# A change to a kernel

A Trainium2 kernel in raw Bass. Each change is traced through the code before it is run; then its result is given, and at the end why.

## The inputs

From the reference program:

~~~python
kernel_name = 'mk_conv_seq_d4_conv_nchw128_r2_38d5db'
~~~

The reference program's inputs, by name, type and shape:

~~~text
x: float32 [32, 64, 56, 56]
L0_conv_w1: float32 [64, 64, 3, 3]
L0_conv_gamma1: float32 [64]
L0_conv_beta1: float32 [64]
L0_conv_w2: float32 [64, 64, 3, 3]
L0_conv_gamma2: float32 [64]
L0_conv_beta2: float32 [64]
L1_conv_ln_g: float32 [64]
L1_conv_ln_b: float32 [64]
L1_conv_in_proj_w: float32 [64, 16]
L1_conv_conv_w: float32 [32, 4]
L1_conv_conv_b: float32 [32]
L1_conv_x_proj_w: float32 [33, 32]
L1_conv_dt_proj_w: float32 [32, 1]
L1_conv_dt_proj_b: float32 [32]
L1_conv_A_log: float32 [32, 16]
L1_conv_D: float32 [32]
L1_conv_out_proj_w: float32 [16, 32]
L2_conv_W1: float32 [32, 4, 64]
L2_conv_b1: float32 [32, 4]
L2_conv_W2: float32 [32, 4, 4, 3, 3]
L2_conv_b2: float32 [32, 4]
L2_conv_W3: float32 [32, 64, 4]
L2_conv_b3: float32 [32, 64]
L3_conv_k_td: float32 [9, 64, 64]
L3_conv_k_dt: float32 [9, 64, 64]
L3_conv_k_lr: float32 [9, 64, 64]
L3_conv_k_rl: float32 [9, 64, 64]
~~~

## The kernel

This version passes the check below. Parts that the changes do not touch are left out, as marked.

~~~python
from contextlib import ExitStack
import concourse.bass as bass
from concourse import mybir
ALU = mybir.AluOpType
ACT = mybir.ActivationFunctionType
F32 = mybir.dt.float32
BF16 = mybir.dt.bfloat16
F32R = mybir.dt.float32r
P = 128
C = 64
HC = 4
GR = 4
DI = 32
NS = 16
H = W = 56
HW = H * W
HALF = W // 2
PIX = H * HALF
KW = 9
# ... lines 20 to 42 stand in the diff
    at, out = 0, {}
    for name, n in pack:
# ... lines 45 to 47 left out
def build(nc, x, pack_a, pack_c, pack_p, pack_d, pack_s, out):
    N = x.shape[0]
    PAIRS = N // 2
    QT = 4
    QR = HALF // QT
    QN = QR * W
    T = 448
    TR = T // W
    KT = HW // T
    ST = 2 * KT
    UN = 4 * GR
    IMG = 8
    GROUPS = N // IMG
    GP = PAIRS // GROUPS
    SPAN = GP * ST
    TILES = PAIRS * ST
    RB = 8
    NB = H // RB
    BN = RB * HALF
    BLOCKS = NB * IMG
# ... lines 68 to 74 left out
    y2 = nc.dram_tensor("y2_nchw", (N, C, H, W), F32, kind="Internal").ap()
    copies = nc.dram_tensor("delta_copy", (2, P, T), F32, kind="Internal").ap()
    conv3 = nc.dram_tensor("conv3_pairs", (N, P, PIX), F32, kind="Internal").ap()
    x3 = nc.dram_tensor("x3_column_pairs", (N, P, H + 2, HALF + 1), F32, kind="Internal").ap()
    with ExitStack() as ctx:
        def sem(name):
            return ctx.enter_context(nc.semaphore(name))
        def sb(stack, name, shape, dt=F32):
            return stack.enter_context(nc.sbuf_tensor(name, shape, dt))
        ps = ctx.enter_context(nc.psum_tensor("ps", [P, 8, 512], F32))
# ... lines 85 to 93 left out
        with ExitStack() as m:
# ... lines 95 to 101 left out
            dlt = sb(m, "dlt", [P, 2, T])
# ... lines 103 to 109 stand in the diff
            lnx = sb(m, "lnx", [P, T])
# ... lines 111 to 132 left out
                hs = sb(states, "hs", [P, UN, T + 1])
# ... lines 134 to 147 left out
        pads_zeroed = sem("pads_zeroed")
        S = {n: sem("c_" + n) for n in (
# ... lines 150 to 156 left out
        spread_in = [sem(f"c_spread_in{i}") for i in range(SLOTS)]
        D = {n: sem("d_" + n) for n in (
# ... lines 159 to 164 stand in the diff
        img_stored = [sem(f"d_img_stored{i}") for i in range(IMG)]
# ... lines 166 to 169 left out
        def wps(name, i, n):
            a = cp[name][0] + i * n
            return wp[:, a:a + n]
        def wcs(name, i, n):
            a = cc[name][0] + i * n
            return wc[:, a:a + n]
# ... lines 176 to 201 left out
        def conv_dve(v, s, ready, i, b, last=False):
# ... lines 203 to 242 left out
        def rstd_act(a, s):
# ... lines 244 to 246 left out
            a.activation(col(8), col(14), ACT.Exp, scale=-0.5).then_inc(s["stat_rstd"], 1)
# ... lines 248 to 252 left out
        UB = [0, 1, 2, 0, 1, 2, 0, 1, 2, 3, 0, 1, 2, 3]
        assert len(UB) == ST
# ... lines 255 to 269 stand in the diff
                self.p, self.t, self.ahead = p, t, False
                self.tile = p * ST + t
                self.next = p * ST + (t + 1)
                self.next_u = UB[(t + 1) % ST]
# ... lines 274 to 312 stand in the diff
            elif back == "z":
                pe.wait_ge(S["sz_ready"], n + 2)
            else:
                pe.wait_ge(S[{"u": "u_ready", "dt": "d_relu"}[back]], n + 1)
        def tmp_pe(pe, st, name, emit):
            n, bank = st.tmp(name)
            wait_bank(pe, st, name)
            emit(ps[:, TMP_BANK + bank, 0:T]).then_inc(S["tmp_done"], 1)
        def conv_tap(pe, st, k):
# ... lines 322 to 338 stand in the diff
                    return pe.matmul(o, wdt[:, :], u[:, st.far_u, :], start=True, stop=True)
            elif name.startswith("bc"):
                def emit(o):
                    return pe.matmul(o, wcs("spread_bc", int(name[2:]), P), u[:, st.next_u, :], start=True, stop=True)
            elif name == "lnc":
                pe.wait_ge(S["x_relu"], st.ln + 1)
                def emit(o):
                    return pe.matmul(o, wcs("centre", 0, P), xres[:, :], start=True, stop=True)
            else:
                pe.wait_ge(S["squared"], st.ln + 1)
# ... lines 349 to 388 left out
        def ln_load(sp, st):
            if not (st.ahead and st.k == 0):
                sp.wait_ge(S["scaled"], st.ln)
            a = st.ln_k * T
            for dst, src in ((lnx, x), (lny, y2)):
                v = src.rearrange("(g n) c h w -> g (n c) (h w)", n=2)
                sp.dma_start(dst[:, :], v[st.ln_pair, :, a:a + T]).then_inc(S["ln_loaded"], 16)
        def ln_prescale(a, st):
            a.wait_ge(S["ln_loaded"], (st.ln + 1) * 32)
            a.activation(lny[:, :], lny[:, :], ACT.Identity, bias=col(SHIFT2), scale=col(SCALE2))\
                .then_inc(S["x_scaled"], 1)
        def ln_sum(g, st):
            g.wait_ge(S["x_scaled"], st.ln + 1)
            g.tensor_tensor(lny[:, :], lny[:, :], lnx[:, :], ALU.add).then_inc(S["x_summed"], 1)
        def ln_relu(a, st):
            a.wait_ge(S["x_summed"], st.ln + 1)
            if not (st.ahead and st.k == 0):
                a.wait_ge(S["centred"], st.ln)
            a.activation(xres[:, :], lny[:, :], ACT.Relu).then_inc(S["x_relu"], 1)
        def ln_scale(g, st):
            g.wait_ge(S["rstd"], st.ln + 1)
            g.tensor_tensor(xcen[:, :], xcen[:, :], lny[:, :], ALU.mult).then_inc(S["scaled"], 1)
        def ln_shift(a, st):
            a.wait_ge(S["scaled"], st.ln + 1)
            if not st.ahead:
                a.wait_ge(S["out_mm"], st.ln_out + 2)
            k = st.ln_k * T + 3
            a.activation(xn[:, k:k + T], xcen[:, :], ACT.Identity, bias=vec_c(1), scale=vec_c(0)).then_inc(S["xn_ready"], 1)
# ... lines 417 to 438 left out
            g.tensor_tensor(dlt[:, 1, :], dlt[:, 0, :], u[:, st.far_u, :], ALU.mult).then_inc(S["delta_u"], 1)
# ... lines 440 to 467 left out
                sp.wait_ge(S["exp_done"], st.tile * UN + 2)
            sp.wait_ge(S["delta"], st.next + 1)
            sp.dma_start(copies[st.par], dlt[:, 0, :]).then_inc(S["dlt_stored"], 16)
        def load_spread(sp, st, j, first=False):
            b, grp = j // GR, j % GR
            if j == 0:
                sp.wait_ge(S["dlt_stored"], st.tile * 16 + 16)
            if not first:
                sp.wait_ge(S["scan_done"], (st.tile - 1) * UN + (j + 9))
            lo = DI * grp + 8 * b
            src = copies[st.t % 2, lo:lo + 8].partition_broadcast(NS)
            sp.dma_start(da[:, j % SLOTS, :], src).then_inc(spread_in[j % SLOTS], 16)
        def unit(st, j):
            return (st, j) if j < UN else (Step(st.p, st.t + 1) if st.t + 1 < ST else Step(st.p + 1, 0), j - UN)
        def spread_du(pe, st, j):
            b, grp = j // GR, j % GR
            if j == 0:
                pe.wait_ge(S["stacked"], (st.tile + 1) * 192)
            pe.wait_ge(S["scan_done"], st.tile * UN + j + 5)
            pe.matmul(ps[:, DU_BANK + j % 4, 0:T], seld[0:96, b, :], stack[:, st.t % 2, grp, :],
                      start=True, stop=True).then_inc(S["du_spread"], 1)
        def decay(a, st, j):
            a.wait_ge(spread_in[j % SLOTS], st.tile * (UN // SLOTS * 16) + (j // SLOTS + 1) * 16)
            a.activation(da[:, j % SLOTS, :], da[:, j % SLOTS, :], ACT.Exp, scale=nega[:, j:j + 1])\
                .then_inc(S["exp_done"], 1)
        def drive(v, st, j):
            n = st.tile * UN + j
            v.wait_ge(S["du_spread"], n + 2)
            if j == 0:
                v.wait_ge(S["bc_ready"], st.tile * 2 + 1)
            du = ps[:, DU_BANK + j % 4, 0:T]
            v.tensor_tensor(du, du, bsp[:, st.t % 2, 0, :], ALU.mult).then_inc(S["dbu_done"], 1)
# ... lines 500 to 546 left out
        def store(sp, tile, par, img, k):
            sp.wait_ge(S["out_evac"], tile * 2 + 5)
            sp.dma_start(x3[img, :, 1 + k * TR:1 + (k + 1) * TR, :], otile[:, par, :, :]).then_inc(S[f"out_stored{par}"], 16)
        def ended(p, t):
# ... lines 551 to 553 left out
            before = p * KT + (t // 2 if par else (t - 1) // 2)
# ... lines 555 to 558 left out
        STEPS = 220
        def direction(m):
            return 0 if m < 56 else 1 if m < 112 else 2 if m < 167 else 3
        def position(m):
            return {0: m, 1: 110 - m, 2: m - 111, 3: 221 - m}[direction(m)]
        def mms_before(m):
# ... lines 565 to 588 stand in the diff
                work[slot] += PE_US[e[0]]
                return slot
            steps = [m for m in range(1, 222) if m != 111]
            for g in range(GROUPS - 1):
                first = (g + 1) * SPAN * UN + STEPS_FROM
                room = SPAN * UN - STEPS_FROM - 18
                before = 0
# ... lines 596 to 612 stand in the diff
                if m == 111:
                    continue
                out.append(("step", GROUPS - 1, m))
                if blocks and m % 8 == 4:
# ... lines 617 to 627 stand in the diff
            return R if g < LAST else R2
        def event_at(tile, j, late):
            return EV_AT.get(tile * UN + j - late)
        def wait_rows(e, g, k):
            if g < LAST:
                e.wait_ge(images_in, (g + 1) * IMG * 16)
            else:
                e.wait_ge(rows_in[k], 16)
# ... lines 636 to 654 stand in the diff
                for ab in range(2):
                    mm = pe.matmul(ps[:, bank, 0:BN], lw[:, ky * 2 + ab, :],
# ... lines 657 to 666 stand in the diff
                pe.wait_ge(D["copied"], G * COPIES + 2)
            else:
                if m == 112:
                    pe.wait_ge(D["copied"], G * COPIES + 86)
                pe.wait_ge(D["row"], G * STEPS + (mms_before(m) + 1))
            for s in range(KS):
# ... lines 673 to 679 stand in the diff
            if bank == TAIL_BANK:
# ... lines 681 to 685 left out
            v.tensor_tensor(dst, ps[:, bank, 0:BN],
                            bedge[:, 0 if k == 0 else 2 if k == NB - 1 else 1, :], ALU.add).then_inc(D["cv_evac"], 1)
        def keep_block(sp, g, b):
            k, i = b // IMG, b % IMG
            n = BLOCK_NO[(g, b)]
            sp.wait_ge(D["cv_evac"], n + 2)
            sp.dma_start(conv3[g * IMG + i, :, k * BN:(k + 1) * BN], staged[:, n % 2, :]).then_inc(staged_out[n % 2], 16)
# ... lines 693 to 766 left out
        def load_block(sp, g, b):
            k, i = b // IMG, b % IMG
            n, t = BLOCK_NO[(g, b)], tile_of(g, b)
            sp.wait_ge(S["out_stored0"], (t // 2 + 2) * 16)
            sp.wait_ge(S["out_stored1"], ((t + 1) // 2 + 2) * 16)
            sp.wait_ge(D["cv_done"], n + 1)
            sp.dma_start(xin[:, n % XIN, :, :], x3[g * IMG + i, :, k * RB:k * RB + RB + 2, :]).then_inc(xin_loaded[n % XIN], 16)
        def load_taps(sp, G, d):
            sp.wait_ge(D["row"], G * STEPS + (55 * d + 1))
            n = (d + 1) % 4
            sp.dma_start(ws[:, n % 2, :], pack_s[:, n * KS * P:(n + 1) * KS * P]).then_inc(ws_in[n % 2], 16)
        def middle(m):
            return m % 55 == 30 if m < 111 else (m - 1) % 55 == 30
        block = ctx.enter_context(nc.Block())
        @block.sync
        def _(sp):
            sp.dma_start(wa[:, :], pack_a).then_inc(wa_in, 16)
            sp.wait_ge(pads_zeroed, 1)
            def load_x(i, b):
                im = i * 2 + b
                rows = x[im].rearrange("c (r two) w -> c r two w", two=2)
                sp.dma_start(xpad[0:C, b, 1:HALF + 1, 1:W + 1], rows[:, :, 1, :]).then_inc(sa[f"in_loaded{b}"], 16)
                sp.dma_start(xpad[C:P, b, 0:HALF, 1:W + 1], rows[:, :, 0, :]).then_inc(sa[f"in_loaded{b}"], 16)
            load_x(0, 0)
            load_x(0, 1)
            sp.dma_start(wp[:, :], pack_p).then_inc(pack_in, 16)
# ... lines 793 to 809 stand in the diff
            with sp.Fori(0, PAIRS - 1) as i:
# ... lines 811 to 819 stand in the diff
            sp.wait_ge(S["ready"], 1)
            for j in range(4):
                load_spread(sp, Step(0, 0), j, first=True)
            for part in (1, 2):
# ... lines 824 to 829 stand in the diff
                    tile, ub, s, k, par, before, img = ended(p, t)
                    if st.has_ln:
                        ln_load(sp, st)
# ... lines 833 to 853 stand in the diff
                                stack_part(sp, st, int(name[4:]))
            tile, ub, s, k, par, before, img = ended(PAIRS, 0)
# ... lines 856 to 864 stand in the diff
                fetch_rows(sp, k)
            for kind, g, n in TAIL:
                if kind == "block":
# ... lines 868 to 871 left out
        def _(pe):
# ... lines 873 to 893 left out
            for half in range(2):
# ... lines 895 to 897 left out
                mm = pe.matmul(ps[o, 7, 0:1], wd[:, cd["b3"][0]:cd["b3"][1]], wd[:, cd["ones"][0]:cd["ones"][1]],
                               start=False, stop=True)
            mm.then_inc(D["prep_mm"], 1)
            pe.matmul(ps[:, 0, 0:P], wps("dt_rows", 0, P)[0:HC, :], wps("dt_rows", 1, P)[0:HC, :],
# ... lines 902 to 908 stand in the diff
            pe_task(pe, st, "dt")
# ... lines 910 to 912 left out
                pe_task(pe, st, name)
# ... lines 914 to 920 stand in the diff
            pe.wait_ge(S["ready"], 1)
# ... lines 922 to 927 left out
            for p in range(PAIRS):
                for t in range(ST):
                    st = Step(p, t)
                    tile, ub, s, k, par, before, img = ended(p, t)
                    for j in range(UN):
                        spread_du(pe, *unit(st, j + LEAD["du"]))
                        for name in PE_AT.get(j, ()):
                            if name == "project":
                                project_out(pe, tile, s, k)
                            elif name == "last3":
# ... lines 938 to 954 stand in the diff
            for kind, g, n in TAIL:
# ... lines 956 to 962 stand in the diff
            a.activation(signs[:, 0, :, :], wa[:, ca["conv1"][0]:ca["conv1"][1]].rearrange("p (t m) -> p t m", m=P),
# ... lines 964 to 972 left out
            for b in range(2):
                a.wait_ge(sa[f"stored{b}"], 16 * PAIRS + 16)
# ... lines 975 to 1005 left out
            a.activation(nega[:, :], wps("a_log", 0, UN), ACT.Exp).then_inc(S["prep"], 1)
# ... lines 1007 to 1045 left out
            for p in range(PAIRS):
                for t in range(ST):
                    st = Step(p, t)
                    tile, ub, s, k, par, before, img = ended(p, t)
                    for j in range(UN):
                        decay(a, *unit(st, j + LEAD["decay"]))
                        for name in ACT_AT.get(j, ()):
                            if name == "silu":
                                a.preload_act_table_set("silu_and_others")
                            elif name == "exp":
                                a.preload_act_table_set("natural_log_exp_and_others")
                            elif name.startswith("cast"):
                                cast_part(a, st, int(name[4]))
                            elif name == "evacuate":
                                evacuate(a, tile, par, before)
                            elif name == "clip":
                                delta_clip(a, st)
                            elif name == "prescale":
                                if st.has_ln:
                                    ln_prescale(a, st)
                            elif name == "relu":
                                if st.has_ln:
                                    ln_relu(a, st)
                            elif name == "shift":
                                if st.has_ln:
                                    ln_shift(a, st)
                            elif st.has_ln or not name.startswith("ln"):
                                act_task(a, st, name)
                        if st.tile % SPAN == 0 and st.tile >= 2 * SPAN:
                            put_image(a, st.tile // SPAN - 2, j // 2, j % 2)
                        g = FIRST_AT.get(st.tile * UN + j)
# ... lines 1077 to 1083 stand in the diff
            for i in range(IMG):
                for half in range(2):
# ... lines 1086 to 1096 left out
            for i in range(IMG):
                a.wait_ge(img_stored[i], GROUPS * 32)
        @block.vector
        def _(v):
# ... lines 1101 to 1114 left out
            batch_stats(v, sbm, 2, SCALE2, SHIFT2)
# ... lines 1116 to 1124 stand in the diff
            v.wait_ge(D["prep_mm"], 1)
            n = [0]
            def step(ins):
                n[0] += 1
                ins.then_inc(D["prep_v"], 1)
# ... lines 1130 to 1165 left out
            for i, lo_ in enumerate((0, RB, H - RB)):
# ... lines 1167 to 1172 stand in the diff
            v.sem_inc(S["exp_done"], 2)
# ... lines 1174 to 1182 left out
            for p in range(PAIRS):
                for t in range(ST):
                    st = Step(p, t)
                    tile, ub, s, k, par, before, img = ended(p, t)
                    for j in range(UN):
                        drive(v, *unit(st, j + LEAD["drive"]))
                        scan(v, st, j)
                        for name in DVE_AT.get(j, ()):
                            if name == "gate":
# ... lines 1192 to 1202 stand in the diff
            v.wait_ge(S["exp_done"], PAIRS * ST * UN + LEAD["decay"] + 2)
            for j in range(LEAD["load"]):
                v.wait_ge(spread_in[j], (PAIRS * ST + 1) * 16)
            for kind, g, n in TAIL:
                if kind == "block":
                    block_out(v, g, n, bank=TAIL_BANK)
                else:
                    new_row(v, g, n)
        @block.gpsimd
        def _(g):
            g.memset(hs[:, :, :], 0.0).then_inc(D["zeroed"], 1)
# ... lines 1214 to 1230 left out
            for p in range(PAIRS):
                for t in range(ST):
                    st = Step(p, t)
                    for j in range(UN):
                        times_c(g, st, j)
                        for name in POOL_AT.get(j, ()):
                            if name == "delta_log":
                                delta_log(g, st)
                            elif name.startswith("rest"):
                                rest_of(g, st, int(name[4]))
                            elif name == "add_x":
                                if st.has_ln:
                                    ln_sum(g, st)
                            elif name == "scale":
                                if st.has_ln:
                                    ln_scale(g, st)
                            else:
                                delta_times_u(g, st)
def pack(np, parts, layout):
    cols, n = columns(layout)
# ... lines 1251 to 1270 left out
def lay_out(np, a):
# ... lines 1272 to 1274 left out
    pa = pack(np, {
        "conv1": pair_blocks(np, c1, 0), "conv2": pair_blocks(np, c2, 0),
        "halves": np.tile(eye / 2, (2, 2)),
        "vecs": np.concatenate([two(a[f"L0_conv_{n}"]) for n in ("gamma1", "beta1", "gamma2", "beta2")]
                               + [np.full((P, 1), EPS, np.float32)], 1)}, PACK_A)
# ... lines 1280 to 1299 stand in the diff
    sel_d = np.zeros((3, 4, HC, 2, 4, NS, HC, 2), np.float32)
# ... lines 1301 to 1307 left out
    block = np.zeros((2, C, 2, C), np.float32)
# ... lines 1309 to 1311 left out
    res = np.zeros((2, C, 2, C), np.float32)
# ... lines 1313 to 1320 stand in the diff
        "vecs": np.concatenate([two(a["L1_conv_ln_g"]), two(a["L1_conv_ln_b"]), four(a["L1_conv_conv_b"]),
# ... lines 1322 to 1328 left out
    pd = pack(np, {
        "w1b1": np.concatenate([a["L2_conv_W1"].reshape(P, C), a["L2_conv_b1"].reshape(P, 1)], 1),
        "w2": w2.reshape(P, 9 * P), "w3": a["L2_conv_W3"].transpose(0, 2, 1).reshape(P, C),
        "ident": np.tile(eye, (2, 1)), "b3": a["L2_conv_b3"], "ones": np.ones((P, 1), np.float32),
# ... lines 1333 to 1348 left out
~~~

## The check

Each version is built for the chip and then run in the instruction-level simulator with its race detector on. The run must end, and the outputs must be finite and agree with the reference within bounds. A version can fail by a data race, a semaphore race, a deadlock, NaN or inf, wrong values, a read of memory that it has not written, or a refusal by the build. The simulator fills memory that was never written with NaN and refuses most reads of bytes that still belong to an earlier tile.

## Change 1, to the kernel above

~~~diff
--- before.py
+++ after.py
@@ -20,23 +20,23 @@
 KS = 5
 PADS = 2
 EPS = 1e-5
-PE_AT = {0: ["tap0"], 1: ["last3", "tap1"], 2: ["tap2", "tap3"], 3: ["z"], 4: ["project"], 5: ["lnc"], 6: ["bc0"],
-         7: ["dt"], 8: ["sum0", "bc1"], 9: ["lnv"], 11: ["sum1"], 14: ["sum2"]}
+PE_AT = {0: ["tap0"], 1: ["last3"], 2: ["tap1"], 3: ["z"], 4: ["project"], 5: ["lnc"], 6: ["bc0"],
+         7: ["dt"], 8: ["sum0", "bc1"], 9: ["lnv"], 11: ["sum1"], 13: ["blk"], 14: ["sum2"]}
 PE_US = {"tap": 0.9, "las": 0.95, "pro": 1.1, "z": 0.9, "lnc": 0.95, "lnv": 0.95, "bc0": 0.9, "bc1": 0.9, "dt": 0.9,
-         "sum": 0.95, "spread": 0.2, "skip": 0.9, "block": 2.25, "step": 1.9}
+         "sum": 0.95, "blk": 2.25, "spread": 0.2, "skip": 0.9, "block": 2.25, "step": 1.9}
 ACT_AT = {0: ["prescale"], 4: ["relu", "cast0"], 5: ["silu", "u", "z", "exp"], 6: ["evacuate"], 7: ["lnc", "cast1"], 8: ["bc0"],
           9: ["dt"], 10: ["dt2", "bc1"], 11: ["lnv"], 15: ["shift", "clip"]}
 DVE_AT = {3: ["gate"]}
 POOL_AT = {1: ["add_x"], 4: ["rest0"], 7: ["rest1"], 10: ["delta_log"], 12: ["scale"], 15: ["delta_u"]}
-SP_AT = {2: ["copy"], 8: ["part0"], 11: ["part1"], 13: ["part2"], 14: ["store"]}
+SP_AT = {2: ["copy"], 8: ["part0"], 11: ["part1"], 10: ["pack"], 13: ["part2"], 14: ["store"]}
 LEAD = {"du": 3, "decay": 4, "drive": 1, "load": 11}
 SLOTS = 16
 TASKS = [{"tap0": "u"}.get(n, n) for j in range(16) for n in PE_AT.get(j, ())
-         if n[:2] in ("bc", "ln", "z", "dt") or n == "tap0"]
+         if n[:2] in ("bc", "ln", "z", "dt", "bl") or n == "tap0"]
 PACK_A = [("conv1", 6 * P), ("conv2", 6 * P), ("halves", P), ("vecs", 5)]
-PACK_C = [("gate_in", 2 * P), ("spread_bc", 2 * P), ("reduce_n", 4 * DI), ("skip", P), ("proj_out", C),
+PACK_C = [("gate_in", P), ("spread_bc", 2 * P), ("reduce_n", 4 * DI), ("skip", P), ("proj_out", C),
           ("residual", 2 * C), ("centre", P), ("average", P), ("vecs", 6)]
-PACK_P = [("conv_in", 2 * P), ("taps", 4 * P), ("select_d", 4 * P), ("dt_rows", 2 * P), ("a_log", 16)]
+PACK_P = [("conv_in", P), ("taps", 2 * P), ("select_d", 4 * P), ("dt_rows", 2 * P), ("a_log", 16)]
 PACK_D = [("w1b1", C + 1), ("w2", 9 * P), ("w3", C), ("ident", C), ("b3", C), ("ones", 1), ("b2", 1)]
 PACK_S = [("scan", 4 * KS * P)]
 def columns(pack):
@@ -103,7 +103,8 @@
             pv = sb(m, "pv", [P, 4, IMG, HALF + 2 * PADS])
             xn = sb(m, "xn", [P, 3 + HW])
             wc = sb(m, "wc", [P, ncc])
-            wtap = sb(m, "wtap", [P, 2, 4, P])
+            wtap = sb(m, "wtap", [P, 2, P])
+            xpack = sb(m, "xpack", [P, 2, T + 2])
             wdt = sb(m, "wdt", [P, P])
             nega = sb(m, "nega", [P, UN])
             seld = sb(m, "seld", [P, 4, P], BF16)
@@ -159,6 +160,7 @@
             "zeroed", "x3_zeroed", "prep_mm", "prep_v", "cv_done", "cv_evac", "mm", "row", "copied")}
         ws_in = [sem(f"d_ws_in{i}") for i in range(2)]
         xin_loaded = [sem(f"d_xin_loaded{i}") for i in range(XIN)]
+        packed = [sem(f"c_packed{i}") for i in range(2)]
         staged_out = [sem(f"d_staged_out{i}") for i in range(2)]
         images_in = sem("d_images_in")
         rows_in = [sem(f"d_rows_in{i}") for i in range(H // RB)]
@@ -255,15 +257,6 @@
         BC = ["bc0", "bc1"]
         AHEAD = [("lnc", 0), ("lnv", 0), ("u", 0), ("z", 0), ("dt", 0), ("lnc", 1), ("lnv", 1), ("bc0", 0), ("bc1", 0),
                  ("lnc", 2), ("lnv", 2), ("u", 1), ("z", 1), ("dt", 1)]
-        BASE = len(AHEAD)
-        AT = {}
-        for t in range(ST):
-            for name in TASKS:
-                if not name.startswith("ln") or t < 4 or t >= 11:
-                    AT[(t, name)] = len(AT)
-        ORDER = list(AT)
-        TMP = len(AT)
-        assert TMP % 2 == 0
         DU_BANK, SCNN_BANK, TMP_BANK, Y_BANK, O_BANK = 0, 4, 5, 7, 7
         class Step:
             def __init__(self, p, t):
@@ -274,39 +267,63 @@
                 self.par = (t + 1) % 2
                 ft = (t + 2) % ST
                 self.far = p * ST + (t + 2)
-                self.far_s, self.far_k, self.far_u = ft // KT, ft % KT, UB[ft]
-                self.far_xn = (p + (t + 2) // ST) * KT + ft % KT + 1
-                self.has_ln = t < 4 or t >= 11
-                self.ln = p * KT + (t + 3 if t < 4 else t - 4)
-                self.ln_k = t + 3 if t < 4 else t - 11
-                self.ln_pair = p if t < 4 else (p + 1) % PAIRS
+                self.far_u = UB[ft]
+                soon, late = (3 if p else 4), ST - 4
+                self.has_ln = t < soon or t >= late and p + 1 < PAIRS
+                self.ln_pair = p if t < soon else (p + 1) % PAIRS
+                self.ln_k = t + KT - soon if t < soon else t - late
+                self.ln = self.ln_pair * KT + self.ln_k
                 self.ln_out = self.tile
             def tmp(self, name):
-                i = AT[(self.t, name)]
-                return self.p * TMP + (i + BASE), (i + BASE) % 2
+                return TASK_DONE[(self.tile, name)], BANK_NO[(self.tile, name)] % 2
             def two_back(self, name):
-                i = AT[(self.t, name)] - 2
-                t, back = ORDER[i]
-                st = Step(self.p, t if i >= 0 else t - ST)
-                return back, st.next if back.startswith("bc") else st.ln if back.startswith("ln") else st.far
+                return TASK_LIST[BANK_NO[(self.tile, name)] - 2]
         class Ahead:
             def __init__(self, k):
                 self.k, self.ahead = k, True
                 self.par, self.next, self.next_u = 0, 0, 0
-                self.far, self.far_s, self.far_k, self.far_u, self.far_xn = k, 0, k, UB[k], k + 1
+                self.far, self.far_u = k, UB[k]
                 self.ln, self.ln_k, self.ln_pair, self.ln_out = k, k, 0, 0
             def tmp(self, name):
                 i = AHEAD.index((name, self.k))
                 return i, i % 2
             def two_back(self, name):
                 i = AHEAD.index((name, self.k)) - 2
-                return AHEAD[i] if i >= 0 else None
+                return TASK_LIST[i] if i >= 0 else None
+        def tile_of(g, b):
+            k, i = b // IMG, b % IMG
+            return (g * GP + i // 2) * ST + i % 2 * KT + min(k + 1, KT - 1)
+        BLOCKS_LEFT = sorted(((g, b) for g in range(GROUPS) for b in range(BLOCKS)), key=lambda e: (tile_of(*e), e[1]))
+        BLOCK_NO = {e: n for n, e in enumerate(BLOCKS_LEFT)}
+        BLOCK_AT = {}
+        TASK_LIST = [(n, k) for n, k in AHEAD]
+        TASK_DONE, BANK_NO, Z_DONE, done = {}, {}, {k: AHEAD.index(("z", k)) + 1 for k in range(2)}, len(AHEAD)
+        for tile in range(TILES):
+            st = Step(tile // ST, tile % ST)
+            for name in TASKS:
+                if name == "blk":
+                    if not BLOCKS_LEFT or tile < tile_of(*BLOCKS_LEFT[0]) + 2:
+                        continue
+                    BLOCK_AT[tile] = BLOCKS_LEFT.pop(0)
+                    TASK_LIST.append((name, BLOCK_NO[BLOCK_AT[tile]]))
+                elif name.startswith("ln") and not st.has_ln:
+                    continue
+                else:
+                    TASK_LIST.append((name, st.next if name.startswith("bc") else st.ln if name.startswith("ln") else st.far))
+                BANK_NO[(tile, name)] = len(TASK_LIST) - 1
+                if name != "blk":
+                    TASK_DONE[(tile, name)] = done
+                    done += 1
+                    if name == "z":
+                        Z_DONE[st.far] = done
         def wait_bank(pe, st, name):
             back = st.two_back(name)
             if back is None:
                 return
             back, n = back
-            if back.startswith("bc"):
+            if back == "blk":
+                pe.wait_ge(D["cv_evac"], n + 2)
+            elif back.startswith("bc"):
                 pe.wait_ge(S["bc_ready"], n * 2 + int(back[2:]) + 1)
             elif back.startswith("ln"):
                 pe.wait_ge(S["squared" if back == "lnc" else "var_copied"], n + 1)
@@ -322,17 +339,23 @@
             n, bank = st.tmp("u")
             if k == 0:
                 wait_bank(pe, st, "u")
-                pe.wait_ge(S["xn_ready"], st.far_xn)
-            a = st.far_k * T + k
-            mm = pe.matmul(ps[:, TMP_BANK + bank, 0:T], wtap[:, st.far_s, k, :], xn[:, a:a + T],
-                           start=(k == 0), stop=(k == 3))
-            if k == 3:
+                pe.wait_ge(packed[st.far % 2], st.far // 2 * 32 + 32)
+            mm = pe.matmul(ps[:, TMP_BANK + bank, 0:T], wtap[:, k, :], xpack[:, st.far % 2, 2 * k:2 * k + T],
+                           start=(k == 0), stop=(k == 1))
+            if k == 1:
                 mm.then_inc(S["tmp_done"], 1)
+        def pack_pixels(sp, tile):
+            if tile >= 2:
+                sp.wait_ge(S["tmp_done"], Z_DONE[tile - 2])
+            s, k = tile % ST // KT, tile % KT
+            sp.wait_ge(S["xn_ready"], tile // ST * KT + k + 1)
+            for shift in range(2):
+                sp.dma_start(xpack[C * shift:C * shift + C, tile % 2, :],
+                             xn[C * s:C * s + C, k * T + shift:k * T + shift + T + 2]).then_inc(packed[tile % 2], 16)
         def pe_task(pe, st, name):
             if name == "z":
                 def emit(o):
-                    a = st.far_k * T + 3
-                    return pe.matmul(o, wcs("gate_in", st.far_s, P), xn[:, a:a + T], start=True, stop=True)
+                    return pe.matmul(o, wcs("gate_in", 0, P), xpack[:, st.far % 2, 2:T + 2], start=True, stop=True)
             elif name == "dt":
                 pe.wait_ge(S["u_ready"], st.far + 1)
                 def emit(o):
@@ -565,24 +588,22 @@
             return m - 1 if m < 112 else m - 2
         def last_of(d):
             return 55 * (d + 1)
-        LATE = {"dve": 2, "act": 6, "first": -3, "load": -8, "keep": 8}
+        LATE = {"dve": 2, "act": 6, "first": -3, "load": -8}
         FETCH, STEPS_FROM = 4 * UN, 6 * UN + 4
-        def tile_of(g, b):
-            k, i = b // IMG, b % IMG
-            return (g * GP + i // 2) * ST + i % 2 * KT + min(k + 1, KT - 1)
         def pe_work():
             out = []
-            for t in range(TILES):
+            for tile in range(TILES):
                 for j in range(UN):
                     us = PE_US["spread"]
                     for name in PE_AT.get(j, ()):
-                        if Step(0, t % ST).has_ln or not name.startswith("ln"):
+                        if name == "blk" and tile not in BLOCK_AT:
+                            continue
+                        if Step(tile // ST, tile % ST).has_ln or not name.startswith("ln"):
                             us += PE_US[name[:3]] + (PE_US["skip"] if name == "sum0" else 0)
                     out.append(us)
             return out
         def slots_of_events():
             work, at = pe_work(), {}
-            last = TILES * UN - 8
             def place(e, slots):
                 slot = min((n for n in slots if n not in at), key=lambda n: (work[n - 1] + 2 * work[n] + work[n + 1], n))
                 at[slot] = e
@@ -596,17 +617,10 @@
                 for n, m in enumerate(steps):
                     want = first + n * room // STEPS + (6 if m >= 112 else 0)
                     before = place(("step", g, m), range(max(before + 3, want - 1), max(before + 4, want + 2)))
-            tail = []
-            for g in range(GROUPS):
-                for b in sorted(range(BLOCKS), key=lambda b: (tile_of(g, b), b)):
-                    ready = (tile_of(g, b) + 2) * UN + 8
-                    if ready > last - 4:
-                        tail.append(("block", g, b))
-                    else:
-                        place(("block", g, b), range(ready, min(ready + 16, last)))
-            return at, tail
-        EV_AT, LEFT = slots_of_events()
-        assert all(b % IMG == IMG - 1 for _, _, b in LEFT)
+            return at
+        EV_AT = slots_of_events()
+        LEFT = [("block", g, b) for g, b in BLOCKS_LEFT]
+        assert all(g == GROUPS - 1 and b % IMG == IMG - 1 for _, g, b in LEFT)
         def tail_events():
             out, blocks = [], list(LEFT)
             for m in range(1, 222):
@@ -617,11 +631,8 @@
                     out.append(blocks.pop(0))
             return out
         TAIL = tail_events()
-        EVENTS = [EV_AT[n] for n in sorted(EV_AT)] + TAIL
-        assert len(EVENTS) == GROUPS * (BLOCKS + STEPS)
-        BLOCK_NO = {e[1:]: n for n, e in enumerate([e for e in EVENTS if e[0] == "block"])}
+        assert len(EV_AT) + len(TAIL) + len(BLOCK_AT) == GROUPS * (BLOCKS + STEPS)
         FIRST_AT = {n + LATE["first"]: e[1] for n, e in EV_AT.items() if e[0] == "step" and e[2] == 1}
-        PREVIOUS = dict(zip(EVENTS[1:], EVENTS))
         LAST = GROUPS - 1
         assert all(TAIL.index(e) < TAIL.index(("step", LAST, e[2] // IMG * RB - 3)) for e in LEFT)
         def image_of(g):
@@ -636,19 +647,8 @@
                 for event in LEFT:
                     if event[2] // IMG == k:
                         e.wait_ge(D["cv_evac"], BLOCK_NO[event[1:]] + 2)
-        def bank_free(pe, event):
-            before = PREVIOUS.get(event)
-            if before is None:
-                return
-            kind, g, n = before
-            if kind == "block":
-                pe.wait_ge(D["cv_evac"], BLOCK_NO[(g, n)] + 2)
-            else:
-                pe.wait_ge(D["row"], g * STEPS + mms_before(n) + 2)
-        def conv_block(pe, g, b, bank=SCNN_BANK):
+        def conv_block(pe, g, b, bank):
             n = BLOCK_NO[(g, b)]
-            if bank == SCNN_BANK:
-                bank_free(pe, ("block", g, b))
             pe.wait_ge(xin_loaded[n % XIN], n // XIN * 16 + 16)
             pe.wait_ge(D["cv_evac"], n + 1)
             for ky in range(3):
@@ -657,10 +657,8 @@
                                    xin[:, n % XIN, ky:ky + RB, ab:ab + HALF],
                                    start=(ky + ab == 0), stop=(ky + ab == 3))
             mm.then_inc(D["cv_done"], 1)
-        def conv_step(pe, G, m, alone=False):
+        def conv_step(pe, G, m):
             d = direction(m)
-            if not alone and PREVIOUS[("step", G, m)][0] == "block":
-                bank_free(pe, ("step", G, m))
             if m == last_of(d) - 54 + (d >= 2):
                 pe.wait_ge(ws_in[d % 2], G * 32 + (d // 2 * 16 + 16))
             if m == 1:
@@ -673,7 +671,7 @@
                 mm = pe.matmul(ps[:, SCNN_BANK, 0:IMG * HALF], ws[:, d % 2, s * P:(s + 1) * P],
                                pv[:, (m - 1) % 4, :, s:s + HALF], start=(s == 0), stop=(s == KS - 1))
             mm.then_inc(D["mm"], 1)
-        def block_out(v, g, b, bank=SCNN_BANK):
+        def block_out(v, g, b, bank):
             k, i = b // IMG, b % IMG
             n = BLOCK_NO[(g, b)]
             v.wait_ge(D["cv_done"], n + 1 + XIN)
@@ -793,17 +791,10 @@
             sp.dma_start(wd[:, :], pack_d).then_inc(pack_in, 16)
             sp.dma_start(wc[:, :], pack_c).then_inc(pack_in, 16)
             sp.dma_start(ws[:, 0, :], pack_s[:, 0:KS * P]).then_inc(ws_in[0], 16)
-            sp.wait_ge(D["zeroed"], 1)
-            blank = hs[:, :, :].rearrange("p n f -> p (n f)")
-            for rows in (0, H + 1):
-                sp.dma_start(x3[0:N, :, rows, :].rearrange("n p w -> p n w"),
-                             blank[:, 0:N * (HALF + 1)].rearrange("p (n w) -> p n w", w=HALF + 1))\
-                    .then_inc(D["x3_zeroed"], 16)
             with sp.Fori(0, PAIRS - 1) as i:
                 for b in range(2):
                     sp.wait_ge(sa["split"], i * 2 + (b + 1))
                     load_x(i + 1, b)
-            sp.wait_ge(D["x3_zeroed"], 32)
             barrier(sp, 1)
             sp.dma_start(yin[:, 0, :], y1[0]).then_inc(sbm["in_loaded0"], 16)
             sp.dma_start(yin[:, 1, :], y1[1]).then_inc(sbm["in_loaded1"], 16)
@@ -811,9 +802,18 @@
                 for b in range(2):
                     sp.wait_ge(sbm["padded"], i * 4 + (b + 1) * 2)
                     sp.dma_start(yin[:, b, :], y1[i * 2 + (2 + b)]).then_inc(sbm[f"in_loaded{b}"], 16)
+            sp.wait_ge(D["zeroed"], 1)
+            blank = hs[:, :, :].rearrange("p n f -> p (n f)")
+            for rows in (0, H + 1):
+                sp.dma_start(x3[0:N, :, rows, :].rearrange("n p w -> p n w"),
+                             blank[:, 0:N * (HALF + 1)].rearrange("p (n w) -> p n w", w=HALF + 1))\
+                    .then_inc(D["x3_zeroed"], 16)
             barrier(sp, 2)
-            for k in range(3):
-                ln_load(sp, Ahead(k))
+            ln_load(sp, Ahead(0))
+            ln_load(sp, Ahead(1))
+            pack_pixels(sp, 0)
+            ln_load(sp, Ahead(2))
+            pack_pixels(sp, 1)
             st = Ahead(0)
             copy_delta(sp, st)
             stack_part(sp, st, 0)
@@ -824,6 +824,8 @@
                 stack_part(sp, st, part)
             for j in range(4, LEAD["load"]):
                 load_spread(sp, Step(0, 0), j, first=True)
+            pack_pixels(sp, 2)
+            sp.wait_ge(D["x3_zeroed"], 32)
             for p in range(PAIRS):
                 for t in range(ST):
                     st = Step(p, t)
@@ -833,21 +835,20 @@
                     for j in range(UN):
                         load_spread(sp, *unit(st, j + LEAD["load"]))
                         e = event_at(st.tile, j, LATE["load"])
-                        if e is not None:
-                            kind, g, n = e
-                            if kind == "block":
-                                load_block(sp, g, n)
-                            elif middle(n):
-                                load_taps(sp, g, direction(n))
-                        e = event_at(st.tile, j, LATE["keep"])
-                        if e is not None and e[0] == "block":
-                            keep_block(sp, e[1], e[2])
+                        if e is not None and middle(e[2]):
+                            load_taps(sp, e[1], direction(e[2]))
+                        if j == 5 and st.tile in BLOCK_AT:
+                            load_block(sp, *BLOCK_AT[st.tile])
+                        if j == 5 and st.tile - 1 in BLOCK_AT:
+                            keep_block(sp, *BLOCK_AT[st.tile - 1])
                         fetch = st.tile * UN + j - st.tile // SPAN * SPAN * UN - FETCH
                         if st.tile >= SPAN and fetch % 4 == 0 and 0 <= fetch < 4 * IMG:
                             fetch_image(sp, st.tile // SPAN - 1, fetch // 4)
                         for name in SP_AT.get(j, ()):
                             if name == "copy":
                                 copy_delta(sp, st)
+                            elif name == "pack":
+                                pack_pixels(sp, st.tile + 3)
                             elif name == "store":
                                 store(sp, tile, par, img, k)
                             else:
@@ -856,9 +857,7 @@
             store(sp, tile, par, N - 1, k)
             for j in range(LEAD["load"]):
                 sp.wait_ge(spread_in[j], (PAIRS * ST + 1) * 16)
-            for n in range(TILES * UN - LATE["keep"], TILES * UN):
-                if n in EV_AT and EV_AT[n][0] == "block":
-                    keep_block(sp, EV_AT[n][1], EV_AT[n][2])
+            keep_block(sp, *BLOCK_AT[TILES - 1])
             sp.wait_ge(S["y_summed"], TILES * 4 + 4)
             sp.wait_ge(S["exp_done"], TILES * UN + LEAD["decay"] + 2)
             for k in range(NB):
@@ -902,7 +901,7 @@
                       start=True, stop=True).then_inc(S["wdt_mm"], 1)
             pe_task(pe, st, "lnv")
             pe.wait_ge(S["wtap_ready"], 1)
-            for k in range(4):
+            for k in range(2):
                 conv_tap(pe, st, k)
             pe_task(pe, st, "z")
             pe.wait_ge(S["wtap_ready"], 2)
@@ -914,7 +913,7 @@
             for name in ("lnc", "lnv"):
                 pe_task(pe, Ahead(2), name)
             st = Ahead(1)
-            for k in range(4):
+            for k in range(2):
                 conv_tap(pe, st, k)
             pe_task(pe, st, "z")
             pe_task(pe, st, "dt")
@@ -938,17 +937,17 @@
                                 sum_states(pe, tile, 3)
                             elif name.startswith("sum"):
                                 sum_states(pe, st.tile, int(name[3:]), UB[t])
+                            elif name == "blk":
+                                if st.tile in BLOCK_AT:
+                                    wait_bank(pe, st, name)
+                                    conv_block(pe, *BLOCK_AT[st.tile], TMP_BANK + BANK_NO[(st.tile, name)] % 2)
                             elif name.startswith("tap"):
                                 conv_tap(pe, st, int(name[3:]))
                             elif st.has_ln or not name.startswith("ln"):
                                 pe_task(pe, st, name)
                         e = event_at(st.tile, j, 0)
                         if e is not None:
-                            kind, g, n = e
-                            if kind == "block":
-                                conv_block(pe, g, n)
-                            else:
-                                conv_step(pe, g, n)
+                            conv_step(pe, e[1], e[2])
             tile, ub, s, k, par, before, img = ended(PAIRS, 0)
             sum_states(pe, tile, 3)
             project_out(pe, tile, s, k)
@@ -956,7 +955,7 @@
                 if kind == "block":
                     conv_block(pe, g, n, bank=TAIL_BANK)
                 else:
-                    conv_step(pe, g, n, alone=True)
+                    conv_step(pe, g, n)
         @block.scalar
         def _(a):
             a.wait_ge(wa_in, 16)
@@ -1077,7 +1076,7 @@
                         if g is not None:
                             first_row(a, g)
                         e = event_at(st.tile, j, LATE["act"])
-                        if e is not None and e[0] == "step":
+                        if e is not None:
                             keep_row(a, e[1], e[2])
             tile, ub, s, k, par, before, img = ended(PAIRS, 0)
             evacuate(a, tile, par, before)
@@ -1116,9 +1115,8 @@
             barrier(v, 2)
             v.memset(u[:, 3, :], 0.0)
             v.wait_ge(pack_in, 48)
-            for s in range(2):
-                for k in range(4):
-                    ins = v.tensor_tensor(wtap[:, s, k, :], wps("conv_in", s, P), wps("taps", k, P), ALU.mult)
+            for k in range(2):
+                v.tensor_tensor(wtap[:, k, :], wps("conv_in", 0, P), wps("taps", k, P), ALU.mult)
             v.tensor_copy(seld[:, :, :], wp[:, cp["select_d"][0]:cp["select_d"][1]].rearrange("p (b m) -> p b m", m=P))\
                 .then_inc(S["wtap_ready"], 1)
             v.memset(lw[:, :, :], 0.0)
@@ -1167,6 +1165,7 @@
                 ins = v.tensor_copy(bedge[:, i, :], bmap[:, lo_:lo_ + RB, :].rearrange("p h j -> p (h j)"))
                 step(ins)
             v.sem_inc(S["ready"], 1)
+            v.wait_ge(D["x3_zeroed"], 32)
             v.sem_inc(D["cv_done"], XIN)
             for name in ("cv_evac", "row", "copied"):
                 v.sem_inc(D[name], 1)
@@ -1192,11 +1191,9 @@
                                 gate(v, tile, ub)
                         e = event_at(st.tile, j, LATE["dve"])
                         if e is not None:
-                            kind, g, n = e
-                            if kind == "block":
-                                block_out(v, g, n)
-                            else:
-                                new_row(v, g, n)
+                            new_row(v, e[1], e[2])
+                        if j == 15 and st.tile in BLOCK_AT:
+                            block_out(v, *BLOCK_AT[st.tile], TMP_BANK + BANK_NO[(st.tile, "blk")] % 2)
             tile, ub, s, k, par, before, img = ended(PAIRS, 0)
             gate(v, tile, ub)
             v.wait_ge(D["copied"], (GROUPS - 1) * COPIES + 1)
@@ -1280,20 +1277,20 @@
     ip = a["L1_conv_in_proj_w"]
     cm = C // HC
     by_group = lambda v: v.reshape((GR, 4, 2) + v.shape[1:])
-    conv_in, gate_in = (np.zeros((2, HC, cm, 2, GR, 4, HC, 2), np.float32) for _ in range(2))
+    conv_in, gate_in = (np.zeros((HC, cm, GR, 4, HC, 2), np.float32) for _ in range(2))
     out_w = np.zeros((GR, 4, HC, 2, HC, cm), np.float32)
     bc = np.zeros((GR, 4, HC, 2, 2, NS, HC, 2), np.float32)
     dtr = np.zeros((HC, 2, GR, 4, HC, 2), np.float32)
     xp = a["L1_conv_x_proj_w"]
     for c in range(HC):
-        for s in range(2):
-            conv_in[s, c, :, s, :, :, c] = by_group(ip[:DI]).transpose(3, 0, 1, 2)
-            gate_in[s, c, :, s, :, :, c] = by_group(ip[DI:]).transpose(3, 0, 1, 2)
+        conv_in[c, :, :, :, c] = by_group(ip[:DI]).transpose(3, 0, 1, 2)
+        gate_in[c, :, :, :, c] = by_group(ip[DI:]).transpose(3, 0, 1, 2)
         out_w[:, :, c, :, c, :] = by_group(np.ascontiguousarray(a["L1_conv_out_proj_w"].T))
         for i in range(2):
             bc[:, :, c, :, i, :, c] = by_group(np.ascontiguousarray(xp[1 + NS * i:1 + NS * (i + 1)].T))[..., None]
         dtr[c, 0, :, :, c] = by_group(xp[0])
         dtr[c, 1, :, :, c] = by_group(a["L1_conv_dt_proj_w"][:, 0])
+    conv_in, gate_in = conv_in.reshape(C, P), gate_in.reshape(C, P)
     place = lambda v: np.broadcast_to(by_group(v)[:, :, None], (GR, 4, HC, 2) + v.shape[1:]).reshape((P,) + v.shape[1:])
     four = lambda v: place(v)[:, None]
     red = np.zeros((NS, HC, 2, 4, 4, HC, 2), np.float32)
@@ -1313,8 +1310,8 @@
     for s in range(2):
         res[s, :, s] = eye
     state = {
-        "conv_in": conv_in.reshape(P, 2 * P), "gate_in": gate_in.reshape(P, 2 * P),
-        "taps": np.broadcast_to(place(a["L1_conv_conv_w"]).T.reshape(1, 4 * P), (P, 4 * P)),
+        "conv_in": np.tile(conv_in, (2, 1)), "gate_in": np.concatenate([np.zeros_like(gate_in), gate_in]),
+        "taps": np.repeat(place(a["L1_conv_conv_w"]).T.reshape(2, 2, P), C, axis=1).transpose(1, 0, 2).reshape(P, 2 * P),
         "skip": np.diag(place(a["L1_conv_D"])), "spread_bc": bc.reshape(P, 2 * P), "select_d": sel_d.reshape(96, 4 * P), "reduce_n": red.reshape(P, 4 * DI),
         "proj_out": out_w.reshape(P, C), "residual": res.reshape(P, 2 * C),
         "centre": np.eye(P, dtype=np.float32) - mean, "average": mean, "dt_rows": dtr.reshape(HC, 2 * P),
~~~

### Trace

1. Hunks in order.
- Constants: two taps instead of four, a `blk` task at PE j=13, `pack` at SP j=10, narrower weight packs.
- SBUF: `wtap` becomes [P,2,P], and `xpack` [P,2,T+2] is new. Semaphores: `packed[0..1]` are new.
- `Step`: new `soon`/`late`, `has_ln`, `ln`. `TASK_LIST`, `TASK_DONE`, `BANK_NO`, `Z_DONE` and `BLOCK_AT` replace `AT`/`ORDER`.
- `wait_bank` gains a `blk` branch. `conv_tap` and `z` read `xpack`. `pack_pixels` is new.
- Event placement now holds only steps. `conv_block`/`block_out` take a bank, and `bank_free` is gone.
- SP: the zero fill of `x3` moves after the second statistics loop. `pack_pixels` calls are added, and load/keep of blocks go to j=5.
- PE, ACT and DVE loops follow. DVE waits for `x3_zeroed`.
- Host side: `conv_in`, `gate_in` and `taps` are repacked.

2. Weights. `xpack` rows 0..63 hold xn from column kT, and rows 64..127 hold it from kT+1. `conv_tap` k reads from column 2k, so the halves see taps 2k and 2k+1. The `taps` reshape(2,2,P), repeated C times and transposed, gives row half `shift` tap 2k+shift. `gate_in` is zero for the upper half; the lower half at column 2 sees xn column kT+3, as the old `a = st.far_k * T + 3` did. The values match.

3. Bounds of the pack DMA. For k=6, shift=1 the end is 2688+1+450 = 3139, which equals 3+HW. The columns a pack needs end at kT+T+3, exactly where `ln_shift` k ends. Source partitions are C*s..C*s+63 and the destination has dim 0 of 64 partitions, so both sides are legal.

4. Is an `xpack` slot overwritten too early? `pack_pixels(sp, 2)` waits for `tmp_done` >= Z_DONE[0] = 4 (`lnc,lnv,u,z`). Tile 3 waits for Z_DONE[1] = 13. `z` is the last reader of a slot and carries the increment. Two DMAs share `packed[i]`, but the wait is for the full 32 more, and the prior pair was already awaited by PE before `z`. The Trainium skill's page on DMA wants the full count when increments are shared; 32, 64, ... are full counts.

5. Can a new `ln_shift` overwrite xn before a pack has read it? The writer of k=0 for the next pair runs at t=10, and the last pack that reads its columns is that of tile 8, issued at t=5. `ln_shift` waits for `out_mm` >= tile+2, and PE reaches projection 10 only after tap0 of step 10 awaited `packed` for tile 12 and earlier taps awaited tile 8. The gap is the same for k=1..6 (ln at step 10+k, pack at 5+k), so this is ordered.

6. First trips. In the prologue `ln_load` 0 and 1 come before pack 0, so PE's `lnc` 1 is not starved by it. At step 0, SP j=10 packs tile 3 and waits for `xn_ready` >= 4, which comes from ACT's `shift` at j=15 of the same step. Does this close a ring? ACT j=15 decays unit 19; SP j=8 has already loaded it. The shift needs Pool `scale` at j=12, hence scan 12 and du unit 13, which PE issued at j=10. PE blocks only at j=13, on `stacked` from `part2`, which nothing before ACT's shift needs. No ring there.

7. Banks of the `blk` task. It is last in a step, and the next step's `u` takes the other bank. `z` is two later and waits `cv_evac` >= n+2 (the initial increment is 1). `block_out` at DVE j=15 waits for `cv_done`, and PE reached j=13 without needing DVE past it. Tail blocks keep `TAIL_BANK`. `load_block` at j=5 of step tile_of+2 or later asks for a store already issued at or before that position. This place is sound.

8. Zero fill. It now reads `hs` after the second loop; `hs` is zeroed by Pool under `zeroed`, and DVE waits for `x3_zeroed` >= 32 before the scans. Whether phase-two buffers share `hs` bytes stands in left-out lines, so nothing is concluded from it.

9. How many `xn_ready` increments are there now? Each `ln_shift` gives one, and it runs only with `st.has_ln` or in the prologue.
- Prologue k=0,1,2: 3.
- Pair 0: soon=4, so t=0..3 gives k=3..6; t=10..13 gives the next pair's k=0..3. That is 8.
- A middle pair: t=0..2 and t=10..13 give 7.
- Last pair: t=0..2 only, since `t >= late and p + 1 < PAIRS` is false. That is 3.
The total is 3 + 8 + 7(PAIRS-2) + 3 = 7·PAIRS. The old code ran three more in the last pair (t=11..13), giving 7·PAIRS+3.

10. Who still waits beyond 7·PAIRS? SP's loop calls `pack_pixels(sp, st.tile + 3)` on every step with no guard. At st.tile = TILES-3 the argument is TILES = 14·PAIRS, so `s, k` = 0, 0 and the line `sp.wait_ge(S["xn_ready"], tile // ST * KT + k + 1)` asks for 7·PAIRS+1. Its first wait, Z_DONE[TILES-2], can be met.

11. Might an initial increment supply the missing one? The passing `conv_tap` waited `xn_ready` >= far_xn = k+1 in the prologue, with no other ordering after the shift printed there. With an offset of one, tile 0's tap could run before its own `ln_shift`, a race in passing code. So the offset is zero and the final value is 7·PAIRS.

12. Consequence. SP stops at step TILES-3, j=10. `part1`, `part2`, `store` and later `load_spread` calls sit behind it on the same queue. PE's `spread_du` for the next tile waits for `stacked` >= (tile+1)*192, which cannot be reached. ACT and DVE then starve. PE's tap0 at step TILES-2 would also wait on `packed` for tile TILES. Nothing that remains can issue another `ln_shift`.

13. Weighing. The slot reuse, xn overwrite, bank rotation and weight layout all close. The unmet `xn_ready` wait in the last pair holds on every schedule. The only open point is the unseen placement of `hs`. The forecast is a hang near the end of the main loop.

Verdict before the run: it deadlocks (chance of passing: 4 in 100).

### Result

The version deadlocked.

~~~text
DeadlockException: Deadlock detected!
simulate(): machine quiescent with 9 timeline(s) still parked — deadlock:
  The program has branches, so an instruction said to be still to come may never run.
  Core 0: SP is stuck at I-14795 (DMACopy, kernel.py:353): c_xn_ready (Sem149) is 112 and must be >= 113. Everything found on this core that adds to it has run; ACT I-60833 (Activation, kernel.py:439) is the last in program order.
  Core 0: PE is stuck at I-41257 (EventSemaphore, just before kernel.py:510): c_stacked (Sem169) is 42688 and must be >= 42816. SP I-14800 (DMACopy, kernel.py:487) would add 16, but comes 3 instructions after I-14795, where SP is stuck; 31 more instructions would add to it.
  Core 0: DVE is stuck at I-85277 (EventSemaphore, just before kernel.py:522): c_du_spread (Sem172) is 3553 and must be >= 3554. PE I-41258 (Matmult, kernel.py:510) would add 1, but comes 1 instruction after I-41257, where PE is stuck; 34 more instructions would add to it.
  Core 0: ACT is stuck at I-61570 (Activation, kernel.py:514): c_spread_in6 (Sem189) is 3552 and must be >= 3568. SP I-14798 (DMACopy, kernel.py:502) would add 16, but comes 2 instructions after I-14795, where SP is stuck; 2 more instructions would add to it.
  Core 0: PL is stuck at I-98423 (TensorTensor, kernel.py:538): c_scan_d
~~~

## Trying a fix

Steps 9 and 10 hold: `c_xn_ready` ends at 112, while SP's `pack_pixels` for tile 224 asks for 113. The repair must cap that count at `PAIRS * KT` for the two surplus packs PE awaits, and drop tile 226's pack, which nobody reads.

~~~diff
--- before.py
+++ after.py
@@ -349,5 +349,5 @@
                 sp.wait_ge(S["tmp_done"], Z_DONE[tile - 2])
             s, k = tile % ST // KT, tile % KT
-            sp.wait_ge(S["xn_ready"], tile // ST * KT + k + 1)
+            sp.wait_ge(S["xn_ready"], min(tile // ST * KT + k + 1, PAIRS * KT))
             for shift in range(2):
                 sp.dma_start(xpack[C * shift:C * shift + C, tile % 2, :],
@@ -849,5 +849,6 @@
                                 copy_delta(sp, st)
                             elif name == "pack":
-                                pack_pixels(sp, st.tile + 3)
+                                if st.tile + 3 < TILES + 2:
+                                    pack_pixels(sp, st.tile + 3)
                             elif name == "store":
                                 store(sp, tile, par, img, k)
~~~

Tiles 224 and 225 now pack the last pair's finished, finite columns after all 112 shifts; nothing writes `xn` afterwards. Both packs remain ordered after `z` of tiles 222 and 223, and PE awaits their full `packed` counts at steps 222 and 223. No real tile's wait changes. The hang came at step 221, so the last steps and the tail, including row fetches in left-out lines, are still unproven; that is the main risk. Chance of passing: 82 in 100.

The patched version passed the check.

The run confirms that the last steps and the tail end correctly once both lines are patched; the patched version was not run on a chip. This cures the fault: tiles up to 223 ask for at most 112 anyway, so no needed order is lost. It keeps the surplus packs of 224 and 225 and the unused work fed by them, which could be guarded instead. With the cap, tile 226's pack would ask for 112 as well, so the guard is not needed to make the `xn_ready` wait reachable; it only drops an unread pack, and the "must" above is too strong for it. The cap and the guard were not tested separately.

## Why change 1 failed

The deciding rule is the code's own arithmetic: a wait can ask for no more than the increments that the whole program issues. The hang page of the Trainium skill names unsatisfiable semaphore waits as a cause, so a chip would hang too (not run).

Before the change, wrapped layer-norm work at t=11..13 of the last pair, with `(p + 1) % PAIRS`, supplied the increments that the look-ahead taps past the last tile asked for.

The trace in hindsight. The forecast of a hang was right. Steps 9 and 10 decided it.

Step 5 is false in one detail: "the gap is the same for k=1..6 (ln at step 10+k, pack at 5+k)". For k=6 the last pack that reads the columns is that of tile 13, issued at step 10, not 11. The conclusion is unharmed.

Step 11 inferred a zero starting offset; the printed final count settles it. Step 12's chain is confirmed by `c_stacked`. Step 8 rested on left-out lines, and steps 5 and 7 also lean on `project_out` and starting increments not printed. The failing run does not settle these; the patched version passed with those parts unchanged.

To carry over. When a software-pipelined loop stops producing work for a nonexistent next iteration, total the semaphore's increments over the prologue and the first, middle and last iterations, with any starting increment, and compare them with the largest wait of every look-ahead consumer in the last steps.
